# A change to a kernel

A Trainium2 kernel in raw Bass. Each change is traced through the code before it is run; then its result is given, and at the end why.

## The inputs

From the reference program:

~~~python
kernel_name = 'mk_conv_preact_d2_conv_nchw256_r2_5adcac'
_drawn_inputs = setup_inputs
def setup_inputs(seed: int=0):
    np.random.seed(seed)
    _w = jnp.asarray
    def _rec_inputs():
        import jax
        import jax.numpy as jnp
        _gk = jax.random.key(seed)
        x = -0.0003929 + 0.9999 * jax.random.normal(jax.random.fold_in(_gk, 1), (16, 128, 32, 32), jnp.float32)
        return x
    x = _rec_inputs()
    def _L0_conv_setup():
        import jax, jax.numpy as jnp
        import numpy as np
        from jax import lax
        BN_EPS = 1e-05
        key = jax.random.key(seed)
        ks = jax.random.split(key, 4)
        B, C1, H, W = (16, 128, 32, 32)
        E, C2, K = (4, 128, 3)
        x = jax.random.normal(ks[0], (B, C1, H, W), dtype=jnp.float32)
        w_route = jax.random.normal(ks[1], (E, C1), dtype=jnp.float32) * 0.02
        b_route = jnp.zeros((E,), dtype=jnp.float32)
        w_experts = jax.random.normal(ks[2], (E, C2, C1, K, K), dtype=jnp.float32) * 0.02
        bn_gamma = jnp.ones((C2,), dtype=jnp.float32)
        bn_beta = jnp.zeros((C2,), dtype=jnp.float32)
        bn_mean = jnp.zeros((C2,), dtype=jnp.float32)
        bn_var = jnp.ones((C2,), dtype=jnp.float32)
        return {'x': x, 'w_route': w_route, 'b_route': b_route, 'w_experts': w_experts, 'bn_gamma': bn_gamma, 'bn_beta': bn_beta, 'bn_mean': bn_mean, 'bn_var': bn_var}
    _L0_conv_all = _L0_conv_setup()
    _L0_conv_in = {k: v for k, v in _L0_conv_all.items() if k in ('w_route', 'b_route', 'w_experts', 'bn_gamma', 'bn_beta', 'bn_mean', 'bn_var')}
    del _L0_conv_all
    def _L1_conv_setup():
        import jax, jax.numpy as jnp
        import numpy as np
        key = jax.random.key(seed)
        kx, kw = jax.random.split(key)
        x = jax.random.normal(kx, (32, 128, 56, 56), dtype=jnp.float32)
        W = jax.random.normal(kw, (128, 128, 3, 3), dtype=jnp.float32)
        return {'x': x, 'W': W}
    _L1_conv_all = _L1_conv_setup()
    _L1_conv_in = {k: v for k, v in _L1_conv_all.items() if k in ('W',)}
    del _L1_conv_all
    return {'x': x, 'L0_conv_w_route': _L0_conv_in['w_route'], 'L0_conv_b_route': _L0_conv_in['b_route'], 'L0_conv_w_experts': _L0_conv_in['w_experts'], 'L0_conv_bn_gamma': _L0_conv_in['bn_gamma'], 'L0_conv_bn_beta': _L0_conv_in['bn_beta'], 'L0_conv_bn_mean': _L0_conv_in['bn_mean'], 'L0_conv_bn_var': _L0_conv_in['bn_var'], 'L1_conv_W': _L1_conv_in['W']}
def setup_inputs(seed=0):
    import zlib
    import numpy as np
    out = dict(_drawn_inputs(seed))
    spreads = {'L0_conv_b_route': (0.0, 0.381),
     'L0_conv_bn_gamma': (1.0, 0.2),
     'L0_conv_bn_beta': (0.0, 0.1),
     'L0_conv_bn_mean': (0.0, 0.1),
     'L0_conv_bn_var': (1.0, 0.2)}
    factors = {'L0_conv_w_route': 52.774}
    for name, (base, spread) in spreads.items():
        noise = np.random.default_rng([zlib.crc32(name.encode()), seed]).standard_normal(out[name].shape)
        drawn = base * np.exp(spread * noise) if base else spread * noise
        out[name] = jnp.asarray(drawn.astype(out[name].dtype))
    for name, factor in factors.items():
        out[name] = (out[name] * factor).astype(out[name].dtype)
    return out
~~~

## The kernel

This version passes the check below.

~~~python
from contextlib import ExitStack
import numpy as np
import concourse.bass as bass
from concourse import mybir
F32 = mybir.dt.float32
F16 = mybir.dt.float16
ALU = mybir.AluOpType
ACT = mybir.ActivationFunctionType
AX_X = mybir.AxisListType.X
B, C, H, W = 16, 128, 32, 32
E, K = 4, 3
HW = H * W
GROUPS = 32
GSIZE = C // GROUPS
PH, PW = H + 2, W + 2
TILES = H // 2
NU = 4
KCO = K * C
BANK = 512
GN_EPS = 1e-5
BN_EPS = 1e-5
ACT_SCALE = 256.0
MORDER = (1, 2, 0, 3)
IN, MID = 0, 1
SQ = 32
SG = SQ // GSIZE
WARM = 10
P_GAMMA, P_BETA, P_MEAN, P_VAR, P_WROUTE, P_BROUTE, P_COLS = 0, 1, 2, 3, 4, 8, 12
def build(nc, x, w_experts, w_sign, params, out):
    x_v = x.rearrange("b c h w -> b c (h w)")
    out_v = out.rearrange("b c h w -> b c (h w)")
    we_v = w_experts.rearrange("p k e x o -> p k e (x o)")
    ws_v = w_sign.rearrange("p y x o -> p (y x o)")
    with ExitStack() as ctx:
        def sb(name, shape, dt=F32):
            return ctx.enter_context(nc.sbuf_tensor(name, shape, dt))
        def psum(name, shape):
            return ctx.enter_context(nc.psum_tensor(name, shape, F32))
        def sem(name):
            return ctx.enter_context(nc.semaphore(name))
        X = sb("X", [C, B * HW])
        UE = sb("UE", [C, E, NU, KCO])
        g1 = sb("g1", [C, E, KCO])
        gsum = sb("gsum", [C, E, KCO])
        U = [sb(f"U{p}", [C, NU, KCO]) for p in range(2)]
        xn = sb("xn", [C, PH, PW])
        V = [sb(f"V{p}", [C, NU, TILES, PW]) for p in range(2)]
        m1s = sb("m1s", [C, BANK])
        m12 = sb("m12", [C, 2, BANK])
        y = sb("y", [C, H, W])
        hn = sb("hn", [C, HW])
        hi = [sb(f"hi{p}", [C, PH, PW], F16) for p in range(2)]
        lo = [sb(f"lo{p}", [C, PH, PW], F16) for p in range(2)]
        ws_raw = sb("ws_raw", [C, K * KCO])
        ws_pos = sb("ws_pos", [C, K * KCO], F16)
        ws_neg = sb("ws_neg", [C, K * KCO], F16)
        ws = sb("ws", [C, K * KCO], F16)
        prm = sb("prm", [C, P_COLS])
        ones = sb("ones", [C, C])
        nhalf = sb("nhalf", [C, 2])
        bn_ve = sb("bn_ve", [C, 1])
        bn_rs = sb("bn_rs", [C, 1])
        bn_scale = sb("bn_scale", [C, 1])
        bn_mscale = sb("bn_mscale", [C, 1])
        bn_shift = sb("bn_shift", [C, 1])
        stat = sb("stat", [C, 2 * SQ])
        nmean = sb("nmean", [C, 2])
        statT = sb("statT", [C, 2 * SQ])
        gsumT = sb("gsumT", [C, SG])
        dev2T = sb("dev2T", [C, SQ])
        spreadT = sb("spreadT", [C, SQ])
        gspreadT = sb("gspreadT", [C, SG])
        normT = sb("normT", [C, 3 * SQ])
        norm = sb("norm", [C, 3 * SQ])
        rstd = sb("rstd", [C, 2])
        gbias = sb("gbias", [C, 2])
        mean, var = stat[:, 0:2], stat[:, SQ:SQ + 2]
        ve, ngmean, dev_in = norm[:, 0:2], norm[:, SQ:SQ + 2], norm[:, 2 * SQ + IN:2 * SQ + IN + 1]
        contrib = sb("contrib", [C, E])
        pooled = sb("pooled", [C, E])
        bshare = sb("bshare", [C, E])
        wroute = sb("wroute", [C, E])
        junk = sb("junk", [C, HW])
        th = sb("th", [C, E])
        warm_out = sb("warm_out", [C, 1])
        hsum = sb("hsum", [C, 1])
        route = sb("route", [C, E])
        pm = [psum(f"pm{k}", [C, BANK]) for k in range(NU)]
        pc = psum("pc", [C, 2, BANK])
        ps_route = psum("ps_route", [C, BANK])
        ps_warm = psum("ps_warm", [C, BANK])
        ps_logits = ps_route[:, 0:E]
        x_loaded = [sem("x_loaded0"), sem("x_loaded1")]
        we_loaded = [sem(f"we_loaded{e}") for e in range(E)]
        ws_loaded = sem("ws_loaded")
        prm_loaded = sem("prm_loaded")
        stored = sem("stored")
        zeroed = sem("zeroed")
        bn_ve_ready = sem("bn_ve_ready")
        bn_rs_ready = sem("bn_rs_ready")
        bn_ready = sem("bn_ready")
        g1_halved = sem("g1_halved")
        gsum_ready = sem("gsum_ready")
        ue_ready = sem("ue_ready")
        ws_ready = sem("ws_ready")
        mean_in_ready = sem("mean_in_ready")
        mean_mid_ready = sem("mean_mid_ready")
        nmean_in_ready = sem("nmean_in_ready")
        nmean_mid_ready = sem("nmean_mid_ready")
        var_in_ready = sem("var_in_ready")
        var_mid_ready = sem("var_mid_ready")
        statT_ready = sem("statT_ready")
        gsumT_ready = sem("gsumT_ready")
        dev2T_ready = sem("dev2T_ready")
        spreadT_ready = sem("spreadT_ready")
        gspreadT_ready = sem("gspreadT_ready")
        normT_ready = sem("normT_ready")
        norm_ready = sem("norm_ready")
        rstd_ready = sem("rstd_ready")
        gbias_ready = sem("gbias_ready")
        contrib_ready = sem("contrib_ready")
        pooled_ready = sem("pooled_ready")
        plogits_ready = sem("plogits_ready")
        route_prm_ready = sem("route_prm_ready")
        tanh_ready = sem("tanh_ready")
        route_ready = sem("route_ready")
        xn_ready = sem("xn_ready")
        v_ready = sem("v_ready")
        mix_first = sem("mix_first")
        mixed = sem("mixed")
        m_ready = sem("m_ready")
        m1_copied = sem("m1_copied")
        m12_ready = sem("m12_ready")
        y_ready = sem("y_ready")
        silu_ready = sem("silu_ready")
        h_ready = sem("h_ready")
        hn_ready = sem("hn_ready")
        hi_ready = sem("hi_ready")
        lo_ready = sem("lo_ready")
        conv_ready = sem("conv_ready")
        out_ready = sem("out_ready")
        def img(i):
            return X[:, bass.ts(i, HW)]
        def has(i):
            return not isinstance(i, int) or 0 <= i < B
        def wait(eng, s, n):
            if not isinstance(n, int) or n > 0:
                eng.wait_ge(s, n)
        def at(i, n):
            return isinstance(i, int) and i == n
        def apart(eng):
            eng.wait_ge(prm_loaded, 16)
        def chained(t):
            return has(t + 2) or has(t)
        def mixed_by(i):
            return (E - 1) * (i + 1) + (NU - 1) * (E - 1)
        def pipeline(eng, step):
            lo_t, hi_t = 2, B - 2
            for t in range(-2, lo_t):
                step(t, t % 2)
            with eng.Fori(lo_t, hi_t - 1, 2) as t:
                step(t, 0)
                step(t + 1, 1)
            for t in range(hi_t, B + 2):
                step(t, t % 2)
        block = ctx.enter_context(nc.Block())
        @block.sync
        def _(sp):
            def load(i, p):
                sp.dma_start(img(i), x_v[i, :, :]).then_inc(x_loaded[p], 16)
            load(0, 0)
            sp.dma_start(prm[:], params).then_inc(prm_loaded, 16)
            for e in range(E):
                sp.dma_start(UE[:, e, 0, :], we_v[:, 0, e, :]).then_inc(we_loaded[e], 16)
                sp.dma_start(UE[:, e, NU - 1, :], we_v[:, 2, e, :]).then_inc(we_loaded[e], 16)
                sp.dma_start(g1[:, e, :], we_v[:, 1, e, :]).then_inc(we_loaded[e], 16)
                if e == 1:
                    load(1, 1)
            sp.dma_start(ws_raw[:], ws_v).then_inc(ws_loaded, 16)
            with sp.Fori(2, B - 1, 2) as i:
                for p in range(2):
                    sp.wait_ge(x_loaded[p], i * 8)
                    load(i + p, p)
            with sp.Fori(0, B - 1) as i:
                sp.wait_ge(out_ready, i + 1)
                sp.dma_start(out_v[i, :, :], img(i)).then_inc(stored, 16)
            for half in range(2):
                sp.wait_ge(out_ready, B + half)
                cols = slice(half * BANK, (half + 1) * BANK)
                sp.dma_start(out_v[B - 1, :, cols], img(B - 1)[:, cols]).then_inc(stored, 16)
            sp.wait_ge(stored, 16 * (B + 1))
        @block.gpsimd
        def _(pool):
            nc.gpsimd.memset(nhalf[:], -0.5).then_inc(zeroed, 1)
            nc.gpsimd.memset(ones[:], 1.0).then_inc(zeroed, 1)
            for buf in (xn, *hi, *lo):
                nc.gpsimd.memset(buf[:, 0:PH:PH - 1, :], 0.0).then_inc(zeroed, 1)
                nc.gpsimd.memset(buf[:, 1:PH - 1, 0:PW:PW - 1], 0.0).then_inc(zeroed, 1)
            nc.gpsimd.memset(stat[:], 0.0).then_inc(zeroed, 1)
            for p in range(2):
                nc.gpsimd.memset(V[p][:].rearrange("p k t w -> p (k t) w")[:, :, 0:PW:PW - 1], 0.0).then_inc(zeroed, 1)
            pool.wait_ge(zeroed, 1)
            pool.wait_ge(bn_ve_ready, 1)
            nc.gpsimd.tensor_tensor(bn_rs[:], bn_ve[:], nhalf[:, 0:1], ALU.pow).then_inc(bn_rs_ready, 1)
            def expert(e):
                pool.wait_ge(we_loaded[e], 48)
                nc.gpsimd.tensor_tensor(gsum[:, e, :], UE[:, e, 0, :], UE[:, e, NU - 1, :], ALU.add) \
                  .then_inc(gsum_ready, 1)
            def sign_weights():
                pool.wait_ge(ws_loaded, 16)
                nc.gpsimd.tensor_scalar(ws_pos[:], ws_raw[:], 0.0, None, ALU.is_gt).then_inc(ws_ready, 1)
                nc.gpsimd.tensor_scalar(ws_neg[:], ws_raw[:], 0.0, None, ALU.is_lt).then_inc(ws_ready, 1)
                pool.wait_ge(ws_ready, 2)
                nc.gpsimd.tensor_tensor(ws[:], ws_pos[:], ws_neg[:], ALU.subtract).then_inc(ws_ready, 1)
            def step(t, p):
                if at(t, -2):
                    expert(0)
                    expert(1)
                if at(t, -1):
                    expert(2)
                    expert(3)
                if at(t, 0):
                    sign_weights()
                if chained(t):
                    pool.wait_ge(norm_ready, t + 3)
                    nc.gpsimd.tensor_tensor(rstd[:], ve, nhalf[:], ALU.pow).then_inc(rstd_ready, 1)
            pipeline(pool, step)
        @block.tensor
        def _(pe):
            def warm():
                for n in range(WARM):
                    nc.tensor.matmul(ps_warm[:, 0:C], ones[:], ones[:], start=True, stop=True)
            def route_logits(i):
                if has(i):
                    pe.wait_ge(pooled_ready, i + 1)
                    nc.tensor.matmul(ps_logits, ones[:], pooled[:], start=True, stop=True) \
                      .then_inc(plogits_ready, 1)
            def condconv_row(t, p, n):
                if not has(t):
                    return
                k = MORDER[n]
                pe.wait_ge(v_ready, NU * t + n + 1)
                if at(t, 0):
                    pe.wait_ge(mixed, (E - 1) * (n + 1))
                elif n == 0:
                    pe.wait_ge(mixed, mixed_by(t))
                if k == 1:
                    wait(pe, m1_copied, t)
                elif k == 2:
                    wait(pe, m12_ready, 2 * t)
                else:
                    wait(pe, y_ready, 2 * t - (1 if k == 0 else 0))
                for kx in range(K):
                    mm = nc.tensor.matmul(pm[k][:], U[p][:, k, kx * C:(kx + 1) * C],
                                          V[p][:, k, :, kx:kx + W], start=(kx == 0), stop=(kx == K - 1))
                mm.then_inc(m_ready, 1)
            def sign_conv(i, p, n):
                part, half, tap = n // (2 * K * K), n // (K * K) % 2, n % (K * K)
                ky, kx = tap // K, tap % K
                if n == 0:
                    pe.wait_ge(hi_ready, i + 1)
                    wait(pe, out_ready, i)
                if n == 2 * K * K:
                    pe.wait_ge(lo_ready, i + 1)
                r = half * (H // 2) + ky
                mm = nc.tensor.matmul(pc[:, half, :], ws[:, tap * C:(tap + 1) * C],
                                      (hi, lo)[part][p][:, r:r + H // 2, kx:kx + W],
                                      start=(part == 0 and tap == 0), stop=(part == 1 and tap == K * K - 1))
                if part == 1 and tap == K * K - 1:
                    mm.then_inc(conv_ready, 1)
            def step(t, p):
                if at(t, -2) or at(t, -1):
                    route_logits(t + 1)
                    if at(t, -1):
                        warm()
                    return
                condconv_row(t, p, 0)
                route_logits(t + 1)
                for n in range(1, NU):
                    condconv_row(t, p, n)
                if at(t, 1):
                    pe.wait_ge(ws_ready, 3)
                if has(t - 1):
                    for n in range(4 * K * K):
                        sign_conv(t - 1, 1 - p, n)
            pe.wait_ge(zeroed, 2)
            pe.wait_ge(prm_loaded, 16)
            pipeline(pe, step)
        @block.scalar
        def _(act):
            def stats_in(i, p):
                if has(i):
                    apart(act)
                    act.wait_ge(x_loaded[p], 16 * (i // 2 + 1) if isinstance(i, int) else 8 * (i - p) + 16)
                    wait(act, statT_ready, i)
                    nc.scalar.activation(junk[:], img(i), ACT.Identity, scale=1.0 / HW,
                                         accum_out=mean[:, IN:IN + 1]).then_inc(mean_in_ready, 1)
                    act.wait_ge(mean_in_ready, i + 1)
                    channel_var(i, IN, nmean_in_ready, var_in_ready)
            def stats_mid(i):
                if has(i):
                    act.wait_ge(mean_mid_ready, i + 1)
                    act.wait_ge(statT_ready, i + 2)
                    channel_var(i, MID, nmean_mid_ready, var_mid_ready)
            def channel_var(i, col, nmean_ready, var_ready):
                c = slice(col, col + 1)
                nc.scalar.activation(nmean[:, c], mean[:, c], ACT.Copy, scale=-HW ** -0.5).then_inc(nmean_ready, 1)
                apart(act)
                act.wait_ge(nmean_ready, i + 1)
                nc.scalar.activation(junk[:], img(i), ACT.Square, bias=nmean[:, c], scale=HW ** -0.5,
                                     accum_out=var[:, c]).then_inc(var_ready, 1)
            def normalise(i):
                if has(i):
                    apart(act)
                    act.wait_ge(gbias_ready, i + 1)
                    nc.scalar.activation(xn[:, 1:1 + H, 1:1 + W],
                                         img(i).rearrange("p (h w) -> p h w", h=H), ACT.Identity,
                                         bias=gbias[:, IN:IN + 1], scale=rstd[:, IN:IN + 1]).then_inc(xn_ready, 1)
            def routing(i):
                if has(i):
                    act.wait_ge(plogits_ready, i + 1)
                    nc.scalar.activation(th[:], ps_logits, ACT.Tanh, scale=0.5).then_inc(tanh_ready, 1)
                    act.wait_ge(tanh_ready, i + 1)
                    if not at(i, 0):
                        act.wait_ge(mixed, mixed_by(i - 1))
                    nc.scalar.activation(route[:], th[:], ACT.Copy, bias=0.5, scale=0.5).then_inc(route_ready, 1)
            def mix(i, p):
                if has(i):
                    act.wait_ge(route_ready, i + 1)
                    if at(i, 0):
                        act.wait_ge(ue_ready, 2)
                    wait(act, m_ready, NU * (i - 1))
                    nc.scalar.activation(U[p][:].rearrange("p k n -> p (k n)"),
                                         UE[:, 0, :, :].rearrange("p k n -> p (k n)"), ACT.Copy,
                                         scale=route[:, 0:1]).then_inc(mix_first, 1)
            def split(i, p):
                if has(i):
                    apart(act)
                    act.wait_ge(gbias_ready, i + 3)
                    nc.scalar.activation(hi[p][:, 1:1 + H, 1:1 + W],
                                         img(i).rearrange("p (h w) -> p h w", h=H), ACT.Identity,
                                         bias=gbias[:, MID:MID + 1], scale=rstd[:, MID:MID + 1]).then_inc(hi_ready, 1)
                    nc.scalar.activation(hn[:], img(i), ACT.Identity, bias=gbias[:, MID:MID + 1],
                                         scale=rstd[:, MID:MID + 1]).then_inc(hn_ready, 1)
            def halve_g1(e):
                act.wait_ge(we_loaded[e], 48)
                nc.scalar.mul(g1[:, e, :], g1[:, e, :], 0.5).then_inc(g1_halved, 1)
            def copy_m1(i):
                if has(i):
                    act.wait_ge(m_ready, NU * i + 1)
                    wait(act, m12_ready, 2 * i)
                    nc.scalar.copy(m1s[:], pm[1][:]).then_inc(m1_copied, 1)
            def silu(i):
                if has(i):
                    act.wait_ge(y_ready, 2 * i + 2)
                    nc.scalar.activation(y[:], y[:], ACT.Silu, bias=bn_shift[:, 0:1],
                                         scale=bn_scale[:, 0:1]).then_inc(silu_ready, 1)
            def step(t, p):
                if at(t, -1):
                    halve_g1(0)
                    halve_g1(1)
                normalise(t + 1)
                if at(t, -1):
                    halve_g1(2)
                routing(t + 1)
                mix(t + 1, 1 - p)
                if at(t, -1):
                    halve_g1(3)
                copy_m1(t)
                split(t - 1, 1 - p)
                stats_in(t + 2, p)
                if at(t, 0):
                    act.wait_ge(bn_ready, 4)
                silu(t)
                stats_mid(t)
            act.wait_ge(zeroed, 1)
            nc.scalar.activation(warm_out[:], nhalf[:, 0:1], ACT.Silu)
            act.wait_ge(zeroed, 15)
            pipeline(act, step)
        @block.vector
        def _(dve):
            v = nc.vector
            def chain_start(t):
                if not chained(t):
                    return
                n = t + 3
                groups = lambda ap: ap.rearrange("p (g k) -> p g k", k=GSIZE)
                spread_out = lambda ap: ap[:].unsqueeze(2).to_broadcast([C, SG, GSIZE])
                devT = normT[:, 2 * SQ:3 * SQ]
                if has(t + 2):
                    dve.wait_ge(var_in_ready, t + 3)
                if has(t):
                    dve.wait_ge(mean_mid_ready, t + 1)
                    dve.wait_ge(var_mid_ready, t + 1)
                v.transpose(statT[:], stat[:]).then_inc(statT_ready, 1)
                dve.wait_ge(statT_ready, n)
                v.tensor_reduce(gsumT[:], groups(statT[:, 0:SQ]), AX_X, ALU.add).then_inc(gsumT_ready, 1)
                dve.wait_ge(gsumT_ready, n)
                v.scalar_tensor_tensor(out=groups(devT), in0=spread_out(gsumT), scalar=-1.0 / GSIZE,
                                       in1=groups(statT[:, 0:SQ]), op0=ALU.mult, op1=ALU.add) \
                 .then_inc(normT_ready, 1)
                v.tensor_scalar(groups(normT[:, SQ:2 * SQ]), spread_out(gsumT), -1.0 / GSIZE, None, ALU.mult) \
                 .then_inc(normT_ready, 1)
                dve.wait_ge(normT_ready, 3 * n - 2)
                v.tensor_tensor(dev2T[:], devT, devT, ALU.mult).then_inc(dev2T_ready, 1)
                dve.wait_ge(dev2T_ready, n)
                v.tensor_tensor(spreadT[:], dev2T[:], statT[:, SQ:2 * SQ], ALU.add).then_inc(spreadT_ready, 1)
                dve.wait_ge(spreadT_ready, n)
                v.tensor_reduce(gspreadT[:], groups(spreadT[:]), AX_X, ALU.add).then_inc(gspreadT_ready, 1)
                dve.wait_ge(gspreadT_ready, n)
                v.tensor_scalar(groups(normT[:, 0:SQ]), spread_out(gspreadT), 1.0 / (GSIZE * ACT_SCALE ** 2),
                                GN_EPS / ACT_SCALE ** 2, ALU.mult, ALU.add).then_inc(normT_ready, 1)
                dve.wait_ge(normT_ready, 3 * n)
                v.transpose(norm[:], normT[:]).then_inc(norm_ready, 1)
            def chain_end(t):
                if not chained(t):
                    return
                dve.wait_ge(rstd_ready, t + 3)
                v.tensor_tensor(gbias[:], ngmean, rstd[:], ALU.mult).then_inc(gbias_ready, 1)
                if has(t + 2):
                    v.tensor_scalar(contrib[:], wroute[:], dev_in, rstd[:, IN:IN + 1], ALU.mult, ALU.mult) \
                     .then_inc(contrib_ready, 1)
                    dve.wait_ge(contrib_ready, t + 3)
                    v.tensor_tensor(pooled[:], contrib[:], bshare[:], ALU.add).then_inc(pooled_ready, 1)
            def expert(e):
                dve.wait_ge(gsum_ready, e + 1)
                dve.wait_ge(g1_halved, e + 1)
                for k, op in ((1, ALU.add), (2, ALU.subtract)):
                    v.scalar_tensor_tensor(out=UE[:, e, k, :], in0=gsum[:, e, :], scalar=0.5, in1=g1[:, e, :],
                                           op0=ALU.mult, op1=op).then_inc(ue_ready, 1)
            def transform(i, p, k):
                if not has(i):
                    return
                if k == MORDER[0]:
                    dve.wait_ge(xn_ready, i + 1)
                    wait(dve, m_ready, NU * (i - 1))
                a, b, op = ((0, 2, ALU.subtract), (1, 2, ALU.add), (2, 1, ALU.subtract), (1, 3, ALU.subtract))[k]
                v.tensor_tensor(V[p][:, k, :, 1:1 + W], xn[:, a:a + H - 1:2, 1:1 + W],
                                xn[:, b:b + H - 1:2, 1:1 + W], op).then_inc(v_ready, 1)
            def mix_first_image(n):
                k = MORDER[n]
                dve.wait_ge(mix_first, 1)
                dve.wait_ge(ue_ready, 2 * E)
                for e in range(1, E):
                    if e > 1:
                        dve.wait_ge(mixed, (E - 1) * n + e - 1)
                    v.scalar_tensor_tensor(out=U[0][:, k, :], in0=UE[:, e, k, :], scalar=route[:, e:e + 1],
                                           in1=U[0][:, k, :], op0=ALU.mult, op1=ALU.add).then_inc(mixed, 1)
            def mix(i, p, e):
                if has(i):
                    if e == 1:
                        dve.wait_ge(mix_first, i + 1)
                    else:
                        dve.wait_ge(mixed, mixed_by(i) - E + e)
                    u = U[p][:].rearrange("p k n -> p (k n)")
                    v.scalar_tensor_tensor(out=u, in0=UE[:, e, :, :].rearrange("p k n -> p (k n)"),
                                           scalar=route[:, e:e + 1], in1=u, op0=ALU.mult, op1=ALU.add) \
                     .then_inc(mixed, 1)
            def low_part(i, p):
                if has(i):
                    dve.wait_ge(hn_ready, i + 1)
                    dve.wait_ge(hi_ready, i + 1)
                    wait(dve, conv_ready, 2 * i - 2)
                    v.tensor_tensor(lo[p][:, 1:1 + H, 1:1 + W], hn[:].rearrange("p (h w) -> p h w", h=H),
                                    hi[p][:, 1:1 + H, 1:1 + W], ALU.subtract).then_inc(lo_ready, 1)
            def inverse(i, part):
                if not has(i):
                    return
                rows = y[:].rearrange("p (t two) w -> p two t w", two=2)
                view = lambda ap: ap.rearrange("p (t w) -> p t w", t=TILES)
                if part == 0:
                    dve.wait_ge(m1_copied, i + 1)
                    dve.wait_ge(m_ready, NU * i + 2)
                    wait(dve, y_ready, 2 * i)
                    v.tensor_tensor(m12[:, 0, :], m1s[:], pm[2][:], ALU.add).then_inc(m12_ready, 1)
                    v.tensor_tensor(m12[:, 1, :], m1s[:], pm[2][:], ALU.subtract).then_inc(m12_ready, 1)
                elif part == 1:
                    dve.wait_ge(m12_ready, 2 * i + 1)
                    dve.wait_ge(m_ready, NU * i + 3)
                    v.tensor_tensor(rows[:, 0, :, :], view(m12[:, 0, :]), view(pm[0][:]), ALU.add).then_inc(y_ready, 1)
                else:
                    dve.wait_ge(m12_ready, 2 * i + 2)
                    dve.wait_ge(m_ready, NU * i + 4)
                    v.tensor_tensor(rows[:, 1, :, :], view(m12[:, 1, :]), view(pm[3][:]), ALU.subtract) \
                     .then_inc(y_ready, 1)
            def residual(i):
                if has(i):
                    dve.wait_ge(silu_ready, i + 1)
                    v.scalar_tensor_tensor(out=img(i), in0=y[:].rearrange("p h w -> p (h w)"), scalar=1.0, in1=img(i),
                                           op0=ALU.mult, op1=ALU.add, accum_out=hsum[:]).then_inc(h_ready, 1)
                    dve.wait_ge(h_ready, i + 1)
                    v.tensor_scalar(mean[:, MID:MID + 1], hsum[:], 1.0 / HW, None, ALU.mult).then_inc(mean_mid_ready, 1)
            def output(i):
                if has(i):
                    dve.wait_ge(conv_ready, 2 * i + 2)
                    v.scalar_tensor_tensor(out=img(i), in0=pc[:].rearrange("p a n -> p (a n)"),
                                           scalar=1.0 / ACT_SCALE, in1=img(i), op0=ALU.mult, op1=ALU.add) \
                     .then_inc(out_ready, 1)
            def output_last():
                for half in range(2):
                    dve.wait_ge(conv_ready, 2 * B - 1 + half)
                    part = img(B - 1)[:, half * BANK:(half + 1) * BANK]
                    v.scalar_tensor_tensor(out=part, in0=pc[:, half, :], scalar=1.0 / ACT_SCALE, in1=part,
                                           op0=ALU.mult, op1=ALU.add).then_inc(out_ready, 1)
            def step(t, p):
                if at(t, B + 1):
                    output_last()
                    return
                output(t - 2)
                if not at(t, 0):
                    chain_end(t - 1)
                if at(t, -1):
                    expert(1)
                for k in MORDER:
                    transform(t + 1, 1 - p, k)
                if at(t, -1):
                    expert(2)
                    expert(3)
                    mix_first_image(0)
                    chain_start(-1)
                    mix_first_image(1)
                    chain_end(-1)
                    mix_first_image(2)
                    mix_first_image(3)
                    return
                mix(t + 1, 1 - p, 1)
                inverse(t, 0)
                inverse(t, 1)
                mix(t + 1, 1 - p, 2)
                inverse(t, 2)
                low_part(t - 1, 1 - p)
                residual(t)
                mix(t + 1, 1 - p, 3)
                chain_start(t)
                if at(t, -2):
                    expert(0)
            dve.wait_ge(prm_loaded, 16)
            v.tensor_scalar(bn_ve[:], prm[:, P_VAR:P_VAR + 1], BN_EPS, None, ALU.add).then_inc(bn_ve_ready, 1)
            v.tensor_scalar(bshare[:], prm[:, P_BROUTE:P_BROUTE + E], 1.0 / C, None, ALU.mult) \
             .then_inc(route_prm_ready, 1)
            v.tensor_scalar(wroute[:], prm[:, P_WROUTE:P_WROUTE + E], 1.0 / ACT_SCALE, None, ALU.mult) \
             .then_inc(route_prm_ready, 1)
            dve.wait_ge(bn_rs_ready, 1)
            v.tensor_tensor(bn_scale[:], bn_rs[:], prm[:, P_GAMMA:P_GAMMA + 1], ALU.mult).then_inc(bn_ready, 1)
            dve.wait_ge(bn_ready, 1)
            v.tensor_tensor(bn_mscale[:], bn_scale[:], prm[:, P_MEAN:P_MEAN + 1], ALU.mult).then_inc(bn_ready, 1)
            dve.wait_ge(bn_ready, 2)
            v.tensor_tensor(bn_shift[:], prm[:, P_BETA:P_BETA + 1], bn_mscale[:], ALU.subtract).then_inc(bn_ready, 1)
            v.tensor_scalar(bn_scale[:], bn_scale[:], 1.0 / ACT_SCALE, None, ALU.mult).then_inc(bn_ready, 1)
            dve.wait_ge(route_prm_ready, 2)
            dve.wait_ge(zeroed, 15)
            pipeline(dve, step)
def kernel(x, L0_conv_w_route, L0_conv_b_route, L0_conv_w_experts, L0_conv_bn_gamma, L0_conv_bn_beta,
           L0_conv_bn_mean, L0_conv_bn_var, L1_conv_W):
    import concourse.bacc as bacc
    from concourse.bass_utils import run_bass_kernel_spmd
    lay = np.ascontiguousarray
    bn = [np.asarray(a)[:, None] for a in (L0_conv_bn_gamma, L0_conv_bn_beta, L0_conv_bn_mean, L0_conv_bn_var)]
    params = bn + [np.asarray(L0_conv_w_route).T, np.broadcast_to(np.asarray(L0_conv_b_route)[None, :], (C, E))]
    arrays = {
        "x": lay(x),
        "w_experts": lay(np.transpose(np.asarray(L0_conv_w_experts), (2, 3, 0, 4, 1))),
        "w_sign": lay(np.transpose(np.asarray(L1_conv_W), (1, 2, 3, 0))),
        "params": lay(np.concatenate(params, axis=1)),
    }
    nc = bacc.Bacc("TRN2", target_bir_lowering=False, num_devices=1)
    args = [nc.dram_tensor(n, a.shape, mybir.dt.from_np(a.dtype), kind="ExternalInput").ap() for n, a in arrays.items()]
    out = nc.dram_tensor("out", (B, C, H, W), F32, kind="ExternalOutput").ap()
    build(nc, *args, out)
    r = run_bass_kernel_spmd(nc, [arrays], core_ids=[0])
    return r.results[0]["out"]
~~~

## The check

Each version is built for the chip and then run in the instruction-level simulator with its race detector on. The run must end, and the outputs must be finite and agree with the reference within bounds. A version can fail by a data race, a semaphore race, a deadlock, NaN or inf, wrong values, a read of memory that it has not written, or a refusal by the build. The simulator fills memory that was never written with NaN and refuses most reads of bytes that still belong to an earlier tile.

## Change 1, to the kernel above

~~~diff
--- before.py
+++ after.py
@@ -21,10 +21,12 @@
 BN_EPS = 1e-5
 ACT_SCALE = 256.0
 MORDER = (1, 2, 0, 3)
+MIX_PARTS = ((slice(1, 2), slice(2, 3), slice(0, NU, 3)), (slice(1, 2), slice(2, 3), slice(0, NU, 3)))
+MIX_PART_OF = (0, 1, 2, 2)
 IN, MID = 0, 1
 SQ = 32
 SG = SQ // GSIZE
-WARM = 10
+WARM = (6, 14)
 P_GAMMA, P_BETA, P_MEAN, P_VAR, P_WROUTE, P_BROUTE, P_COLS = 0, 1, 2, 3, 4, 8, 12
 def build(nc, x, w_experts, w_sign, params, out):
     x_v = x.rearrange("b c h w -> b c (h w)")
@@ -84,7 +86,7 @@
         th = sb("th", [C, E])
         warm_out = sb("warm_out", [C, 1])
         hsum = sb("hsum", [C, 1])
-        route = sb("route", [C, E])
+        route = [sb(f"route{p}", [C, E]) for p in range(2)]
         pm = [psum(f"pm{k}", [C, BANK]) for k in range(NU)]
         pc = psum("pc", [C, 2, BANK])
         ps_route = psum("ps_route", [C, BANK])
@@ -152,8 +154,12 @@
             eng.wait_ge(prm_loaded, 16)
         def chained(t):
             return has(t + 2) or has(t)
+        def parts_before(i):
+            if isinstance(i, int):
+                return sum(len(MIX_PARTS[j]) if j < len(MIX_PARTS) else 1 for j in range(i))
+            return i + sum(len(parts) - 1 for parts in MIX_PARTS)
         def mixed_by(i):
-            return (E - 1) * (i + 1) + (NU - 1) * (E - 1)
+            return (E - 1) * parts_before(i + 1)
         def pipeline(eng, step):
             lo_t, hi_t = 2, B - 2
             for t in range(-2, lo_t):
@@ -174,8 +180,7 @@
                 sp.dma_start(UE[:, e, 0, :], we_v[:, 0, e, :]).then_inc(we_loaded[e], 16)
                 sp.dma_start(UE[:, e, NU - 1, :], we_v[:, 2, e, :]).then_inc(we_loaded[e], 16)
                 sp.dma_start(g1[:, e, :], we_v[:, 1, e, :]).then_inc(we_loaded[e], 16)
-                if e == 1:
-                    load(1, 1)
+            load(1, 1)
             sp.dma_start(ws_raw[:], ws_v).then_inc(ws_loaded, 16)
             with sp.Fori(2, B - 1, 2) as i:
                 for p in range(2):
@@ -227,8 +232,8 @@
             pipeline(pool, step)
         @block.tensor
         def _(pe):
-            def warm():
-                for n in range(WARM):
+            def warm(products):
+                for n in range(products):
                     nc.tensor.matmul(ps_warm[:, 0:C], ones[:], ones[:], start=True, stop=True)
             def route_logits(i):
                 if has(i):
@@ -240,8 +245,8 @@
                     return
                 k = MORDER[n]
                 pe.wait_ge(v_ready, NU * t + n + 1)
-                if at(t, 0):
-                    pe.wait_ge(mixed, (E - 1) * (n + 1))
+                if isinstance(t, int) and t < len(MIX_PARTS):
+                    pe.wait_ge(mixed, (E - 1) * (parts_before(t) + MIX_PART_OF[n] + 1))
                 elif n == 0:
                     pe.wait_ge(mixed, mixed_by(t))
                 if k == 1:
@@ -270,14 +275,16 @@
                     mm.then_inc(conv_ready, 1)
             def step(t, p):
                 if at(t, -2) or at(t, -1):
+                    if at(t, -1):
+                        warm(WARM[0])
                     route_logits(t + 1)
                     if at(t, -1):
-                        warm()
+                        warm(WARM[1])
                     return
-                condconv_row(t, p, 0)
-                route_logits(t + 1)
-                for n in range(1, NU):
+                for n in range(NU):
                     condconv_row(t, p, n)
+                    if n == (1 if at(t, 0) else 0):
+                        route_logits(t + 1)
                 if at(t, 1):
                     pe.wait_ge(ws_ready, 3)
                 if has(t - 1):
@@ -316,23 +323,27 @@
                     nc.scalar.activation(xn[:, 1:1 + H, 1:1 + W],
                                          img(i).rearrange("p (h w) -> p h w", h=H), ACT.Identity,
                                          bias=gbias[:, IN:IN + 1], scale=rstd[:, IN:IN + 1]).then_inc(xn_ready, 1)
-            def routing(i):
+            def routing(i, p):
                 if has(i):
                     act.wait_ge(plogits_ready, i + 1)
                     nc.scalar.activation(th[:], ps_logits, ACT.Tanh, scale=0.5).then_inc(tanh_ready, 1)
                     act.wait_ge(tanh_ready, i + 1)
-                    if not at(i, 0):
-                        act.wait_ge(mixed, mixed_by(i - 1))
-                    nc.scalar.activation(route[:], th[:], ACT.Copy, bias=0.5, scale=0.5).then_inc(route_ready, 1)
+                    if not isinstance(i, int) or i >= 2:
+                        act.wait_ge(mixed, mixed_by(i - 2))
+                    nc.scalar.activation(route[p][:], th[:], ACT.Copy, bias=0.5, scale=0.5).then_inc(route_ready, 1)
             def mix(i, p):
                 if has(i):
                     act.wait_ge(route_ready, i + 1)
                     if at(i, 0):
                         act.wait_ge(ue_ready, 2)
+                        for rows in MIX_PARTS[0]:
+                            nc.scalar.activation(U[p][:, rows, :], UE[:, 0, rows, :], ACT.Copy,
+                                                 scale=route[p][:, 0:1]).then_inc(mix_first, 1)
+                        return
                     wait(act, m_ready, NU * (i - 1))
                     nc.scalar.activation(U[p][:].rearrange("p k n -> p (k n)"),
                                          UE[:, 0, :, :].rearrange("p k n -> p (k n)"), ACT.Copy,
-                                         scale=route[:, 0:1]).then_inc(mix_first, 1)
+                                         scale=route[p][:, 0:1]).then_inc(mix_first, 1)
             def split(i, p):
                 if has(i):
                     apart(act)
@@ -357,16 +368,17 @@
                                          scale=bn_scale[:, 0:1]).then_inc(silu_ready, 1)
             def step(t, p):
                 if at(t, -1):
-                    halve_g1(0)
-                    halve_g1(1)
+                    for e in range(E - 1):
+                        halve_g1(e)
+                if at(t, 0):
+                    copy_m1(t)
                 normalise(t + 1)
                 if at(t, -1):
-                    halve_g1(2)
-                routing(t + 1)
+                    halve_g1(E - 1)
+                routing(t + 1, 1 - p)
                 mix(t + 1, 1 - p)
-                if at(t, -1):
-                    halve_g1(3)
-                copy_m1(t)
+                if not at(t, 0):
+                    copy_m1(t)
                 split(t - 1, 1 - p)
                 stats_in(t + 2, p)
                 if at(t, 0):
@@ -422,12 +434,12 @@
                      .then_inc(contrib_ready, 1)
                     dve.wait_ge(contrib_ready, t + 3)
                     v.tensor_tensor(pooled[:], contrib[:], bshare[:], ALU.add).then_inc(pooled_ready, 1)
-            def expert(e):
-                dve.wait_ge(gsum_ready, e + 1)
-                dve.wait_ge(g1_halved, e + 1)
-                for k, op in ((1, ALU.add), (2, ALU.subtract)):
-                    v.scalar_tensor_tensor(out=UE[:, e, k, :], in0=gsum[:, e, :], scalar=0.5, in1=g1[:, e, :],
-                                           op0=ALU.mult, op1=op).then_inc(ue_ready, 1)
+            def expert(e, k):
+                if k == 1:
+                    dve.wait_ge(gsum_ready, e + 1)
+                    dve.wait_ge(g1_halved, e + 1)
+                v.scalar_tensor_tensor(out=UE[:, e, k, :], in0=gsum[:, e, :], scalar=0.5, in1=g1[:, e, :],
+                                       op0=ALU.mult, op1=ALU.add if k == 1 else ALU.subtract).then_inc(ue_ready, 1)
             def transform(i, p, k):
                 if not has(i):
                     return
@@ -437,24 +449,24 @@
                 a, b, op = ((0, 2, ALU.subtract), (1, 2, ALU.add), (2, 1, ALU.subtract), (1, 3, ALU.subtract))[k]
                 v.tensor_tensor(V[p][:, k, :, 1:1 + W], xn[:, a:a + H - 1:2, 1:1 + W],
                                 xn[:, b:b + H - 1:2, 1:1 + W], op).then_inc(v_ready, 1)
-            def mix_first_image(n):
-                k = MORDER[n]
-                dve.wait_ge(mix_first, 1)
-                dve.wait_ge(ue_ready, 2 * E)
+            def mix_part(i, n):
+                rows = MIX_PARTS[i][n]
+                dve.wait_ge(mix_first, n + 1 if i == 0 else len(MIX_PARTS[0]) + i)
+                dve.wait_ge(ue_ready, 2 * E - (1 if i == 0 and n == 0 else 0))
                 for e in range(1, E):
                     if e > 1:
-                        dve.wait_ge(mixed, (E - 1) * n + e - 1)
-                    v.scalar_tensor_tensor(out=U[0][:, k, :], in0=UE[:, e, k, :], scalar=route[:, e:e + 1],
-                                           in1=U[0][:, k, :], op0=ALU.mult, op1=ALU.add).then_inc(mixed, 1)
+                        dve.wait_ge(mixed, (E - 1) * (parts_before(i) + n) + e - 1)
+                    v.scalar_tensor_tensor(out=U[i][:, rows, :], in0=UE[:, e, rows, :], scalar=route[i][:, e:e + 1],
+                                           in1=U[i][:, rows, :], op0=ALU.mult, op1=ALU.add).then_inc(mixed, 1)
             def mix(i, p, e):
                 if has(i):
                     if e == 1:
-                        dve.wait_ge(mix_first, i + 1)
+                        dve.wait_ge(mix_first, i + len(MIX_PARTS[0]))
                     else:
                         dve.wait_ge(mixed, mixed_by(i) - E + e)
                     u = U[p][:].rearrange("p k n -> p (k n)")
                     v.scalar_tensor_tensor(out=u, in0=UE[:, e, :, :].rearrange("p k n -> p (k n)"),
-                                           scalar=route[:, e:e + 1], in1=u, op0=ALU.mult, op1=ALU.add) \
+                                           scalar=route[p][:, e:e + 1], in1=u, op0=ALU.mult, op1=ALU.add) \
                      .then_inc(mixed, 1)
             def low_part(i, p):
                 if has(i):
@@ -506,34 +518,62 @@
                 if at(t, B + 1):
                     output_last()
                     return
-                output(t - 2)
-                if not at(t, 0):
-                    chain_end(t - 1)
-                if at(t, -1):
-                    expert(1)
-                for k in MORDER:
-                    transform(t + 1, 1 - p, k)
-                if at(t, -1):
-                    expert(2)
-                    expert(3)
-                    mix_first_image(0)
-                    chain_start(-1)
-                    mix_first_image(1)
-                    chain_end(-1)
-                    mix_first_image(2)
-                    mix_first_image(3)
-                    return
-                mix(t + 1, 1 - p, 1)
-                inverse(t, 0)
-                inverse(t, 1)
-                mix(t + 1, 1 - p, 2)
-                inverse(t, 2)
-                low_part(t - 1, 1 - p)
-                residual(t)
-                mix(t + 1, 1 - p, 3)
-                chain_start(t)
                 if at(t, -2):
-                    expert(0)
+                    chain_start(t)
+                    for k in (1, 2):
+                        expert(0, k)
+                elif at(t, -1):
+                    first_kernels()
+                elif at(t, 0):
+                    first_image()
+                else:
+                    if at(t, B):
+                        chain_end(t - 1)
+                        output(t - 2)
+                    else:
+                        output(t - 2)
+                        chain_end(t - 1)
+                    for k in MORDER:
+                        transform(t + 1, 1 - p, k)
+                    mix(t + 1, 1 - p, 1)
+                    inverse(t, 0)
+                    inverse(t, 1)
+                    mix(t + 1, 1 - p, 2)
+                    inverse(t, 2)
+                    low_part(t - 1, 1 - p)
+                    residual(t)
+                    mix(t + 1, 1 - p, 3)
+                    chain_start(t)
+            def first_kernels():
+                chain_end(-2)
+                for k in (1, 2):
+                    expert(1, k)
+                transform(0, 0, 1)
+                for k in (1, 2):
+                    expert(2, k)
+                expert(3, 1)
+                mix_part(0, 0)
+                transform(0, 0, 2)
+                expert(3, 2)
+                mix_part(0, 1)
+                chain_start(-1)
+                transform(0, 0, 0)
+                chain_end(-1)
+                transform(0, 0, 3)
+                mix_part(0, 2)
+            def first_image():
+                transform(1, 1, 1)
+                transform(1, 1, 2)
+                mix_part(1, 0)
+                mix_part(1, 1)
+                inverse(0, 0)
+                inverse(0, 1)
+                inverse(0, 2)
+                transform(1, 1, 0)
+                transform(1, 1, 3)
+                residual(0)
+                mix_part(1, 2)
+                chain_start(0)
             dve.wait_ge(prm_loaded, 16)
             v.tensor_scalar(bn_ve[:], prm[:, P_VAR:P_VAR + 1], BN_EPS, None, ALU.add).then_inc(bn_ve_ready, 1)
             v.tensor_scalar(bshare[:], prm[:, P_BROUTE:P_BROUTE + E], 1.0 / C, None, ALU.mult) \
~~~

### Trace

1. The hunks, in order.
 - Constants: `MIX_PARTS` splits images 0 and 1 into rows {1}, {2}, {0,3}; `MIX_PART_OF` maps row order to part; `WARM` becomes (6, 14).
 - `route` becomes two [C, E] buffers.
 - `parts_before` is new; `mixed_by` is rewritten over it (semaphore `mixed`).
 - sync: `load(1, 1)` moves behind all the expert loads.
 - tensor: `warm(products)` writes `ps_warm` on both sides of `route_logits(0)`; `condconv_row` has new `mixed` counts; `route_logits(1)` moves behind row n=1 at t=0.
 - scalar: `routing` writes `route[p]`; `mix(0)` becomes three activations on `mix_first`; `halve_g1` calls move; `copy_m1(0)` goes before `normalise(1)`.
 - vector: `expert(e, k)`, `mix_part` and `mix` counts change; `step` is rearranged into `first_kernels` and `first_image`; at t = B `chain_end` precedes `output`.

2. Counts of `mixed`. `parts_before` gives 0, 3, 6, 7 for i = 0..3. The symbolic form is i + 4, so i = 2 gives 6 in both forms. `mixed_by(0)` = 9, `mixed_by(1)` = 18, `mixed_by(2)` = 21. DVE increments 9 for image 0, 9 for image 1 and 3 for each later image, which agrees. `condconv_row` waits 3, 6, 9, 9 at t=0 and 12, 15, 18, 18 at t=1. With `MORDER` (1, 2, 0, 3) and parts (0, 1, 2, 2), each row's part is complete at its count. In `mix`, image 2 at e=2 waits 21 - 4 + 2 = 19, the first increment of that image.

3. Counts of `mix_first`. ACT adds three for image 0, then one per image. `mix_part(0, n)` waits n + 1; `mix_part(1, n)` waits 3 + 1 = 4; `mix(i)` waits i + 3, so 5 at i=2 and 18 at i=15. These match. The step slice `slice(0, NU, 3)` selects rows 0 and 3 as a free-dimension stride, and the partition dimension is untouched, so the operand is legal.

4. `route` parity. At t=-1, p is 1, so `routing(0, 0)` writes `route[0]`, and `mix_part(0, n)` reads `route[0]`. Image 1 uses `route[1]`. Is `route[0]` overwritten too early by image 2? `act.wait_ge(mixed, mixed_by(i - 2))` waits for 9, all of image 0. At symbolic t=2 the image is 3 and the count is 3·1 + 15 = 18, which is all of image 1.

5. `UE` in the first mix. `mix_part(0, 0)` runs with `ue_ready` 7: experts 0, 1 and 2 give six and `expert(3, 1)` the seventh, and it reads only row k=1. `mix_part(0, 1)` waits 8, after `expert(3, 2)`. ACT's `mix(0)` waits `ue_ready` 2, while rows 0 and 3 of expert 0 arrived under `we_loaded[0]` 48 in `halve_g1(0)`.

6. Can the prologue deadlock? DVE at t=-2 does `chain_start(-2)` on `var_in_ready` 1, then `expert(0, 1)` on `g1_halved` 1; ACT reaches `halve_g1(0)` without any DVE wait beyond the statistics. `chain_end(-2)` gives gbias 1 and pooled 1. ACT runs `normalise(0)`, `halve_g1(3)`, `routing(0)`, `mix(0)` and `stats_in(1)`. DVE's `chain_start(-1)` needs `var_in_ready` 2 from that `stats_in(1)`. PE rows 0 and 1 need `mixed` 3 and 6, both made before `chain_end(-1)`, and `route_logits(1)` needs `pooled_ready` 2 from it. No cycle appears.

7. `first_image`: `mix_part(1, 0)` needs `mix_first` 4, from ACT after `routing(1)` on `plogits_ready` 2. ACT's `copy_m1(0)` needs only `m_ready` 1. `inverse(0, *)` needs `m_ready` 4, row 3 of image 0, behind v_ready 4 and mixed 9, both from t=-1. `silu(0)` needs `y_ready` 2, and `mix_part(1, 2)` comes after `residual(0)`. This advances.

8. `ps_route` between PE and ACT: `route_logits(1)` follows `pooled_ready` 2, which follows `var_in_ready` 2, which ACT raises after its explicit wait on `tanh_ready` 1. The bank is ordered.

9. Now `xn`, a single buffer written by ACT `normalise` and read by all four `transform` rows on DVE. What keeps `normalise(1)` from overwriting image 0 before its last transform has read it? The only data wait in `normalise` is `act.wait_ge(gbias_ready, i + 1)`, that is 2; `apart(act)` is satisfied early. `gbias_ready` 2 is raised in `chain_end(-1)`. In the earlier order, step -1 ran `for k in MORDER: transform(t + 1, ...)` completely before `chain_end(-1)`. In `first_kernels` the order is `transform(0, 0, 0)`, `chain_end(-1)`, `transform(0, 0, 3)`. So `transform(0, 0, 3)` is issued after the increment that releases the writer.

10. Does another ACT wait close it? Between `stats_in(1)` and `normalise(1)` ACT has only `copy_m1(0)`, since at t=-1 `silu` and `stats_mid` do nothing. `copy_m1(0)` waits `m_ready` 1. That is PE row n=0 (k=1), which needs `v_ready` 1 and `mixed` 3, neither of which covers `v_ready` 4. No ACT wait reaches the k=3 transform, which is DVE's fourth `v_ready` increment.

11. The overlap. After gbias, DVE issues `contrib`, waits on `contrib_ready`, issues `pooled`, then reads xn rows 1..31 and 3..33 at step 2 (`a, b` = 1, 3), columns 1:33. ACT meanwhile may write `xn[:, 1:1 + H, 1:1 + W]` with image 1. The Trainium skill's overview page says the engines run in parallel and are ordered only through semaphores, so these two accesses are unordered. The row-3 product of image 0 could take values of image 1, finite ones.

12. Is the same gap in later images? In `first_image` all four `transform(1, 1, *)` precede `chain_end(0)` of step 1, which gives gbias 3. In the general step the transforms of t + 1 precede `chain_end(t)`, one step later. So the hole is only at image 0, k=3.

13. Remaining places. At t = B, `chain_end(15)` before `output(14)` touches gbias and rstd only, while `output(14)` works on pc and image 14. The previous gbias reader, `split(14)`, precedes `silu(15)` on ACT, which leads to the statistics behind `chain_start(15)`. The moved `load(1, 1)` raises the same `x_loaded[1]`, waited for at 16.

14. Weighing: the counts and buffer parities hold, and no deadlock is seen. The unordered pair on `xn`, DVE reading in `transform(0, 0, 3)` against ACT writing in `normalise(1)`, exists on every schedule, because no semaphore path joins them. The race detector is expected to report it; wrong values would be the secondary effect.

Verdict before the run: it fails with a data race (chance of passing: 4 in 100).

### Result

The version failed with a data race.

~~~text
RaceCondition: Single-core race (core 0)
READ(xn) without proper synchronization with prior op WRITE(xn) which is Activation instruction #19, but this READ is only synchronized with Activation instructions through #17.
Prior Instruction I-684 : ACT Activation wait:S[gbias_ready]>=2 out=[dt.float32@xn_set+35:[[1156, 128], [34, 32], [1, 32]]] in=[dt.float32@X_set+1024:[[16384, 128], [1, 1024]], dt.float32@gbias_set:[[2, 128], [1, 1]], dt.float32@rstd_set:[[2, 128], [1, 1]], 0] func=ActivationFunctionType.Identity  update:S[xn_ready]++1
Current Instruction I-1025 : DVE TensorTensor out=[dt.float32@V0_set+1633:[[2176, 128], [34, 16], [1, 32]]] in=[dt.float32@xn_set+35:[[1156, 128], [68, 16], [1, 32]], dt.float32@xn_set+103:[[1156, 128], [68, 16], [1, 32]]] op=AluOpType.subtract  update:S[v_ready]++1
~~~

## Trying a fix

Step 9 of the trace found it: I-1025 is `transform(0, 0, 3)`, and I-684 is `normalise(1)`, released by `gbias_ready` 2. A repair has to put the read before `chain_end(-1)`, which raises that count; swapping two DVE lines needs no new wait.

~~~diff
--- before.py
+++ after.py
@@ -559,6 +559,6 @@
                 chain_start(-1)
                 transform(0, 0, 0)
+                transform(0, 0, 3)
                 chain_end(-1)
-                transform(0, 0, 3)
                 mix_part(0, 2)
             def first_image():
~~~

All four reads of image 0 in `xn` now stand ahead of the DVE instruction that raises `gbias_ready` to 2, as in the passing version. `v_ready` keeps its order 1, 2, 0, 3 and its counts. The moved transform waits for nothing that `chain_end(-1)` supplies, so no deadlock arises. Left is a second race the first one hid, perhaps among the new `mix_part` calls or `route` buffers; their counts hold on recount, so a pass is likely. Chance of passing: 92 in 100.

The patched version passed the check.

The pass confirms that moving the k = 3 transform ahead of `chain_end(-1)` removes the reported race and that the race detector finds no second one; the patched version was not run on a chip. The patch cures the fault without a new wait. It gives up issuing `chain_end(-1)` one transform earlier. The try says that a repair has to put the read before `chain_end(-1)`; it does not have to. The other place to mend was `normalise`, with a wait on `v_ready` 4 before image 1 is written.

## Why change 1 failed

The deciding rule comes from the Trainium skill's overview: engines run in parallel, only semaphores order them, and unsynchronised access to the same memory is a real hazard. Before the change every transform of image 0 stood ahead of the increment that releases the writer, so DVE's in-order queue protected the buffer. A chip could compute image 0's fourth product from image 1; not run.

The trace in hindsight. Step 9 decided it, and steps 10 and 11 closed the escape. One detail of step 13 is wrong: `chain_end(15)` does not touch `gbias` and `rstd` only, since it also reads `ngmean`, a slice of `norm`; its conclusion stands. The patched version's simulator pass also settles, for the checker, the doubts about `mixed` and `mix_first` counts, `route` parity, the rest of the prologue's order and `chain_end(15)` before `output(14)`, since the patch leaves those lines alone. The finite mixed values of step 11 were not observed: the failing run shows the race report alone.

To carry over. When compute reads of a single buffer are interleaved with a chain of compute instructions whose semaphore releases that buffer's next writer on another engine, check that every read of the old contents is issued before that increment on the engine that makes it, or that some other wait of the writer covers it.
